# A change to a kernel

A Trainium2 kernel in raw Bass. Each change is traced through the code before it is run; then its result is given, and at the end why.

## The inputs

The reference program's inputs, by name, type and shape:

~~~text
dense_ctx: float32 [512, 16]
ids: int32 [512, 32]
tbl_0: float32 [125000, 32]
tbl_1: float32 [1250, 32]
tbl_2: float32 [12500, 32]
tbl_3: float32 [12500, 32]
tbl_4: float32 [12500, 32]
tbl_5: float32 [12500, 32]
tbl_6: float32 [1250, 32]
tbl_7: float32 [1250, 32]
tbl_8: float32 [125000, 32]
tbl_9: float32 [1000, 32]
tbl_10: float32 [1250, 32]
tbl_11: float32 [1250, 32]
tbl_12: float32 [1000, 32]
tbl_13: float32 [125000, 32]
tbl_14: float32 [125000, 32]
tbl_15: float32 [125000, 32]
tbl_16: float32 [1250, 32]
tbl_17: float32 [1250, 32]
tbl_18: float32 [125000, 32]
tbl_19: float32 [125000, 32]
tbl_20: float32 [1250, 32]
tbl_21: float32 [12500, 32]
tbl_22: float32 [1000, 32]
tbl_23: float32 [12500, 32]
tbl_24: float32 [12500, 32]
tbl_25: float32 [1250, 32]
tbl_26: float32 [1000, 32]
tbl_27: float32 [1000, 32]
tbl_28: float32 [1000, 32]
tbl_29: float32 [1250, 32]
tbl_30: float32 [1000, 32]
tbl_31: float32 [1000, 32]
W_top1: float32 [272, 512]
b_top1: float32 [512]
W_top2: float32 [512, 256]
b_top2: float32 [256]
W_top3: float32 [256, 1]
L0_rec_filter_0: float32 [1, 1024, 128]
L0_rec_filter_1: float32 [1, 4096, 128]
~~~

## The kernel

This version passes the check below.

~~~python
from contextlib import ExitStack
import concourse.bass as bass
from concourse import mybir
FP32 = mybir.dt.float32
FP32R = mybir.dt.float32r
INT32 = mybir.dt.int32
ALU = mybir.AluOpType
ACT = mybir.ActivationFunctionType
B, F, D = 512, 32, 32
N1 = N2 = 128
DENSE, H1, H2 = 16, 512, 256
P = 128
BLOCKS = B // P
DC = 4
COLS = DC * P
CPB = D // DC
CHUNKS = BLOCKS * CPB
HG = COLS // N2
GROUPS = F // HG
EACH = GROUPS // 2
SLOTS = DC * GROUPS
SHIFTS = F // 2
COPIES = P // F
UNROLL = 2
CPAIRS = DC // 2
TREE = 3
TOTALS = 4
DVE_PAIR = {0: 1, 4: 0, 8: 2, 12: 3, 16: 4}
PAIR_ORDER = list(DVE_PAIR.values())
PE_PRODUCT = {8: 1, 14: 2, 18: 3, 20: 0, 22: 4}
PRODUCT_ORDER = list(PE_PRODUCT.values())
ACT_HIGH16, DVE_LOW16 = 9, 12
ACT_HIGH, DVE_LOW, DVE_SUM = 25, 28, 0
ACT_X0 = 17
ACT_TURN, PE_TURN, ACT_TURNED = 4, 8, 13
DVE_Z1_HALF, DVE_Z1, DVE_Z2, PE_Z2, ACT_Z2 = 8, 12, 16, 22, 25
STEPS = 5
def dlrm_tower(nc, ids, tables, w0_ab, w0_ba, w0_half, w1, w_top1, b_top1, w_top2, b_top2, w_top3, dense_t,
               identity, parity, x0_dram, out):
    ctx = ExitStack()
    with ctx:
        def sb(name, shape, dt=FP32):
            return ctx.enter_context(nc.sbuf_tensor(name, shape, dt))
        def sem(name):
            return ctx.enter_context(nc.semaphore(name))
        ident = sb("ident", [P, P])
        ids_sb = sb("ids_sb", [P, BLOCKS, F], INT32)
        ids_next = sb("ids_next", [P, F], INT32)
        rows_next = sb("rows_next", [P, F, D])
        rows = sb("rows", [P, BLOCKS, F, D])
        x0 = [sb(f"x0_{i}", [P, F, DC]) for i in range(2)]
        turn_in = sb("turn_in", [P, DC * F])
        turned = sb("turned", [P, P])
        x4 = [sb(f"x4_{i}", [P, COLS]) for i in range(2)]
        shifts = [sb(f"shifts_{i}", [P, STEPS, COLS]) for i in range(2)]
        pair = [sb(f"pair_{i}", [P, COLS]) for i in range(3)]
        pair16 = sb("pair16", [P, COLS])
        pair16_hl = sb("pair16_hl", [P, COLS], FP32R)
        w0_sb = sb("w0_sb", [P, STEPS - 1, N1])
        w0_t = sb("w0_t", [P, STEPS - 1, N1])
        w0_half_sb = sb("w0_half_sb", [P, N1])
        w0_half_r = sb("w0_half_r", [P, N1], FP32R)
        w0_half_hl = sb("w0_half_hl", [P, N1], FP32R)
        parity_sb = sb("parity_sb", [P, 2])
        w1_sb = sb("w1_sb", [P, F, N2])
        w1_high = sb("w1_high", [P, F * N2], FP32R)
        w1_low = sb("w1_low", [P, F * N2], FP32R)
        cur_high = [sb(f"cur_high_{i}", [P, COLS], FP32R) for i in range(2)]
        cur_low = [sb(f"cur_low_{i}", [P, COLS], FP32R) for i in range(2)]
        sum1 = sb("sum1", [P, BLOCKS, DC, P])
        acc = sb("acc", [P, 4, 2, N2])
        parts = [[sb(f"parts_{i}{j}", [P, EACH * HG * N2]) for j in range(2)] for i in range(2)]
        half = sb("half", [P, 1024 + 512])
        left = [sb(f"left_{i}", [P, 2, 2, N2]) for i in range(TOTALS)]
        total = sb("total", [P, 2, N2])
        sum2 = sb("sum2", [P, BLOCKS, 2, N2])
        z2_rows = sb("z2_rows", [P, BLOCKS, N2])
        wt1 = sb("wt1", [P, 2, H1])
        wt1_dense = sb("wt1_dense", [DENSE, H1])
        wt2 = sb("wt2", [P, H1 // P, H2])
        wt3 = sb("wt3", [P, H2 // P])
        bt1 = sb("bt1", [P, H1 // P])
        bt2 = sb("bt2", [P, H2 // P])
        dense_sb = sb("dense_sb", [DENSE, B])
        z1 = sb("z1", [P, B])
        z1_half = sb("z1_half", [P, BLOCKS, 2, P])
        z2 = sb("z2", [P, B])
        free = w1_sb[:].rearrange("p h n -> p (h n)")
        a1 = free[:, 0:H1 // P * B].rearrange("p (k b) -> p k b", b=B)
        a2 = free[:, H1 // P * B:(H1 + H2) // P * B].rearrange("p (k b) -> p k b", b=B)
        y_sb = sb("y_sb", [1, B])
        bank = [ctx.enter_context(nc.psum_tensor(f"bank{i}", [P, COLS], FP32)) for i in range(8)]
        dve_bank, act_bank, cur_bank, turn_bank = bank[0:4], bank[4:6], bank[6], bank[7]
        a1_bank, a2_bank, y_bank = [cur_bank, act_bank[0], act_bank[1], dve_bank[0]], dve_bank[1:3], dve_bank[3]
        ids_in = sem("ids_in")
        w1_in = sem("w1_in")
        w0_in = sem("w0_in")
        top_in = sem("top_in")
        zeroed = sem("zeroed")
        w1_high_done = sem("w1_high_done")
        w1_low_done = sem("w1_low_done")
        w0_done = sem("w0_done")
        w0_half_high = sem("w0_half_high")
        gathered = sem("gathered")
        ids_moved = sem("ids_moved")
        rows_ready = sem("rows_ready")
        x0_ready = sem("x0_ready")
        turn_ready = sem("turn_ready")
        transposed = sem("transposed")
        turned_ready = sem("turned_ready")
        written = sem("written")
        loaded = sem("loaded")
        paired = sem("paired")
        high16 = sem("high16")
        low16 = sem("low16")
        multiplied = sem("multiplied")
        cur_high_ready = sem("cur_high_ready")
        cur_low_ready = sem("cur_low_ready")
        summed = sem("summed")
        for_dve = sem("for_dve")
        for_act = sem("for_act")
        mac = sem("mac")
        act_prod = sem("act_prod")
        tree = sem("tree")
        left_free = sem("left_free")
        folded = sem("folded")
        last_tree = sem("last_tree")
        z1_step = sem("z1_step")
        z2_step = sem("z2_step")
        z2_turned = sem("z2_turned")
        z2_ready = sem("z2_ready")
        top_product = sem("top_product")
        top_relu = sem("top_relu")
        y_ready = sem("y_ready")
        y_out = sem("y_out")
        block = ctx.enter_context(nc.Block())
        MACS = HG * EACH
        PAIRS = CHUNKS * CPAIRS
        WRITES, LOADS = 2, 1 + STEPS
        def wait(eng, semaphore, value):
            if not isinstance(value, int) or value > 0:
                eng.wait_ge(semaphore, value)
        def block_of(chunk):
            if isinstance(chunk, int):
                return chunk // CPB
            return (chunk >> (CPB.bit_length() - 1)).with_bounds(min_val=0, max_val=BLOCKS - 1)
        def in_block(chunk):
            if isinstance(chunk, int):
                return chunk % CPB
            return (chunk & (CPB - 1)).with_bounds(min_val=0, max_val=CPB - 1)
        def products_before(chunk, step):
            return (chunk - 1) * STEPS + PRODUCT_ORDER.index(step) + 1
        def body_loop(eng, body):
            body(0, True, False)
            with eng.Fori(1, CHUNKS // UNROLL - 1) as turn:
                body(turn * UNROLL, False, False)
            body(CHUNKS - UNROLL, False, True)
        @block.sync
        def _(sp):
            sp.dma_start(ids_sb[:], ids.rearrange("(k p) f -> p k f", p=P)).then_inc(ids_in, 16)
            sp.dma_start(ident[:], identity).then_inc(w0_in, 16)
            sp.dma_start(w0_sb[:], w0_ab).then_inc(w0_in, 16)
            sp.dma_start(w0_t[:], w0_ba).then_inc(w0_in, 16)
            sp.dma_start(w0_half_sb[:], w0_half).then_inc(w0_in, 16)
            sp.dma_start(parity_sb[:], parity).then_inc(w0_in, 16)
            sp.dma_start(w1_sb[:], w1.rearrange("(h m) n -> m h n", h=F)).then_inc(w1_in, 16)
            sp.dma_start(wt1[:], w_top1[0:2 * P, :].rearrange("(k p) n -> p k n", p=P)).then_inc(top_in, 16)
            sp.dma_start(wt1_dense[:], w_top1[2 * P:, :]).then_inc(top_in, 16)
            sp.dma_start(wt2[:], w_top2.rearrange("(k p) n -> p k n", p=P)).then_inc(top_in, 16)
            sp.dma_start(wt3[:], w_top3).then_inc(top_in, 16)
            sp.dma_start(bt1[:], b_top1).then_inc(top_in, 16)
            sp.dma_start(bt2[:], b_top2).then_inc(top_in, 16)
            sp.dma_start(dense_sb[:], dense_t).then_inc(top_in, 16)
            def shift_through_dram(c, u):
                sp.wait_ge(turned_ready, c + 1)
                wait(sp, loaded, (c - 1) * (LOADS * 16))
                to = x0_dram[u]
                for first_field, fields in ((0, F), (F, SHIFTS)):
                    if first_field > 0:
                        wait(sp, paired, (c - 1) * STEPS)
                    sp.dma_start(to[first_field:first_field + fields, :].rearrange("f (d b) -> (f d) b", d=DC),
                                 turned[0:fields * DC, :]).then_inc(written, 16)
                sp.wait_ge(written, (c + 1) * (WRITES * 16))
                def load(dst, first_field, field_step):
                    src = bass.AP(to.tensor, to.offset + first_field * COLS,
                                  [[COLS, F], [field_step * COLS, COPIES], [1, COLS]])
                    sp.dma_start(dst, src).then_inc(loaded, 16)
                load(x4[u][:], 0, 0)
                load(shifts[u][:, 0, :], SHIFTS, 0)
                for step in range(1, STEPS):
                    load(shifts[u][:, step, :], (step - 1) * COPIES, 1)
            shift_through_dram(0, 0)
            shift_through_dram(1, 1)
            def body(first_chunk, first, last):
                for u in range(UNROLL):
                    if not last:
                        shift_through_dram(first_chunk + u + 2, u)
            body_loop(sp, body)
            sp.wait_ge(y_ready, 1)
            sp.dma_start(out.rearrange("b o -> o b"), y_sb[:]).then_inc(y_out, 16)
            sp.wait_ge(y_out, 16)
        @block.gpsimd
        def _(pool):
            pool.wait_ge(ids_in, 16)
            for f in range(F):
                nc.gpsimd.indirect_dma_start(
                    out=rows[:, 0, f, :], out_offset=None, in_=tables[f],
                    in_offset=bass.IndirectOffsetOnAxis(ids_sb[:, 0, f:f + 1], 0)).then_inc(gathered, 16)
            def sum_parts(pair_no, t):
                tile = pair_no * 2 + t % 2
                src, width, at = parts[t // 2 % 2][t % 2], EACH * HG * N2 // 2, 0
                if t % 2 == 0:
                    pool.wait_ge(act_prod, (pair_no + 1) * (2 * EACH))
                    pool.wait_ge(mac, (pair_no + 1) * (2 * MACS))
                for level in range(TREE):
                    if level > 0:
                        pool.wait_ge(tree, tile * TREE + level)
                    if level == TREE - 1:
                        dst = left[t // 2 % TOTALS][:, t % 2, :, :].rearrange("p l n -> p (l n)")
                        pool.wait_ge(left_free, pair_no + 1)
                    else:
                        dst = half[:, at:at + width]
                    nc.gpsimd.tensor_tensor(dst, src[:, 0:width], src[:, width:2 * width],
                                            ALU.add).then_inc(tree, 1)
                    src, at, width = dst, at + width, width // 2
            tiles = CPB * DC
            rows_at = tiles - 2 * DC - 3
            EARLY = F * (tiles - 1 - rows_at) // tiles
            late = {t: [] for t in range(tiles)}
            for f in range(EARLY, F):
                late[(f - EARLY) * (rows_at - 1) // (F - EARLY)].append(f)
            for f in range(EARLY):
                late[rows_at + 1 + f * (tiles - 1 - rows_at) // EARLY].append(f)
            def gather(f):
                nc.gpsimd.indirect_dma_start(
                    out=rows_next[:, f, :], out_offset=None, in_=tables[f],
                    in_offset=bass.IndirectOffsetOnAxis(ids_next[:, f:f + 1], 0)).then_inc(gathered, 16)
            def fetch_ids(k):
                nc.gpsimd.tensor_copy(ids_next[:], ids_sb[:, bass.ds(k, 1), :].rearrange(
                    "p o f -> p (o f)")).then_inc(ids_moved, 1)
                pool.wait_ge(ids_moved, k)
            def block_body(k, next_block, one_after):
                for t in range(tiles if next_block else tiles - 1):
                    sum_parts(k * (tiles // 2) + t // 2, t)
                    if next_block and t == rows_at:
                        pool.wait_ge(gathered, (k + 2) * (F * 16))
                        nc.gpsimd.tensor_copy(
                            rows[:, bass.ds(k + 1, 1), :, :].rearrange("p o f d -> p (o f d)"),
                            rows_next[:].rearrange("p f d -> p (f d)")).then_inc(rows_ready, 1)
                        if one_after:
                            fetch_ids(k + 2)
                            pool.wait_ge(rows_ready, k + 2)
                    if (next_block and t < rows_at) or (one_after and t > rows_at):
                        for f in late[t]:
                            gather(f)
            pool.wait_ge(gathered, F * 16)
            nc.gpsimd.memset(half[:, 0:1], 0.0).then_inc(rows_ready, 1)
            fetch_ids(1)
            for f in range(EARLY):
                gather(f)
            with pool.Fori(0, BLOCKS - 2) as k:
                block_body(k, True, True)
            block_body(BLOCKS - 2, True, False)
            block_body(BLOCKS - 1, False, False)
        def rows_of(c):
            return rows[:, bass.ds(block_of(c), 1), :, bass.ds(in_block(c) * DC, DC)].rearrange("p o f d -> p (o f) d")
        def act_x0_waits(act, c):
            wait(act, act_prod, (c - 1) * (2 * EACH * CPAIRS))
            wait(act, mac, (c - 1) * (2 * MACS * CPAIRS))
        def act_x0(act, c, u):
            nc.scalar.copy(x0[u][:], rows_of(c)).then_inc(x0_ready, 1)
        def act_turn_waits(act, c):
            act.wait_ge(rows_ready, block_of(c) + 1)
            wait(act, transposed, c)
        def act_turn(act, c):
            nc.scalar.copy(turn_in[:].rearrange("p (f d) -> p f d", d=DC), rows_of(c)).then_inc(turn_ready, 1)
        def act_turned(act, c):
            act.wait_ge(transposed, c + 1)
            wait(act, written, c * (WRITES * 16))
            nc.scalar.copy(turned[:], turn_bank[:, 0:P]).then_inc(turned_ready, 1)
        def act_high16(act, c):
            act.wait_ge(paired, c * STEPS + PAIR_ORDER.index(0) + 1)
            wait(act, multiplied, products_before(c, 0))
            nc.scalar.copy(pair16_hl[:], pair16[:]).then_inc(high16, 1)
        def act_high(act, c, u):
            act.wait_ge(multiplied, (c + 1) * STEPS)
            wait(act, for_dve, (c - 1) * (2 * EACH * CPAIRS))
            nc.scalar.activation(cur_high[u][:], cur_bank[:], ACT.Relu).then_inc(cur_high_ready, 1)
        @block.scalar
        def _(act):
            act.wait_ge(w0_in, 5 * 16)
            nc.scalar.copy(w0_half_r[:], w0_half_sb[:]).then_inc(w0_half_high, 1)
            act.wait_ge(w1_in, 16)
            nc.scalar.copy(w1_high[:], w1_sb[:].rearrange("m h n -> m (h n)")).then_inc(w1_high_done, 1)
            act_turn_waits(act, 0)
            act_turn(act, 0)
            act_turned(act, 0)
            act_turn_waits(act, 1)
            act_turn(act, 1)
            act_turned(act, 1)
            act_x0(act, 0, 0)
            act_high16(act, 0)
            act_high(act, 0, 0)
            def body(first_chunk, first, last):
                for u in range(UNROLL):
                    c = first_chunk + u
                    for q in range(CPAIRS):
                        pair_no = c * CPAIRS + q
                        if q == 0:
                            act.wait_ge(x0_ready, c + 1)
                        wait(act, tree, (pair_no - 2) * (2 * TREE) + TREE + 1)
                        for e in range(EACH):
                            for ab in range(2):
                                slot = q * 2 * GROUPS + 4 * e + ab
                                if slot == ACT_X0 and not (last and u == UNROLL - 1):
                                    act_x0_waits(act, c + 1)
                                if slot == ACT_TURN and not last:
                                    act_turn_waits(act, c + 2)
                                act.wait_ge(for_act, (pair_no * EACH + e) * 2 + ab + 1)
                                for i in range(HG):
                                    h, at = 2 * e * HG + i, (e * HG + i) * N2
                                    ins = nc.scalar.activation(
                                        parts[q][ab][:, at:at + N2], act_bank[ab][:, i * N2:(i + 1) * N2],
                                        ACT.Copy, scale=x0[u][:, h, 2 * q + ab:2 * q + ab + 1])
                                ins.then_inc(act_prod, 1)
                                if slot == ACT_X0 and not (last and u == UNROLL - 1):
                                    act_x0(act, c + 1, 1 - u)
                                if slot == ACT_HIGH16 and not (last and u == UNROLL - 1):
                                    act_high16(act, c + 1)
                                if slot == ACT_HIGH and not (last and u == UNROLL - 1):
                                    act_high(act, c + 1, 1 - u)
                                if slot == ACT_TURN and not last:
                                    act_turn(act, c + 2)
                                if slot == ACT_TURNED and not last:
                                    act_turned(act, c + 2)
                                if slot == ACT_Z2 and last and u == UNROLL - 1:
                                    act.wait_ge(z2_turned, 1)
                                    nc.scalar.copy(z2[:, 0:B - P], turn_bank[:, 0:B - P]).then_inc(z2_ready, 1)
            body_loop(act, body)
            act.wait_ge(z2_turned, 2)
            nc.scalar.copy(z2[:, B - P:], turn_bank[:, B - P:]).then_inc(z2_ready, 1)
            act.wait_ge(top_in, 7 * 16)
            for i in range(H1 // P):
                act.wait_ge(top_product, i + 1)
                nc.scalar.activation(a1[:, i, :], a1_bank[i][:], ACT.Relu,
                                     bias=bt1[:, i:i + 1]).then_inc(top_relu, 1)
            for i in range(H2 // P):
                act.wait_ge(top_product, H1 // P + i + 1)
                nc.scalar.activation(a2[:, i, :], a2_bank[i][:], ACT.Relu,
                                     bias=bt2[:, i:i + 1]).then_inc(top_relu, 1)
            act.wait_ge(top_product, H1 // P + H2 // P + 1)
            nc.scalar.copy(y_sb[:], y_bank[0:1, :]).then_inc(y_ready, 1)
        def dve_pair(dve, c, u, step):
            dve.wait_ge(loaded, (c + 1) * (LOADS * 16))
            if step == 0:
                wait(dve, low16, c)
                wait(dve, high16, c)
                dst = pair16
            else:
                before = products_before(c + 1, 1) if step == 4 else products_before(c, {1: 4}.get(step, step))
                wait(dve, multiplied, before)
                dst = pair[step % 3]
            nc.vector.tensor_tensor(dst[:], shifts[u][:, step, :], x4[u][:], ALU.mult).then_inc(paired, 1)
        def dve_low16(dve, c):
            dve.wait_ge(high16, c + 1)
            nc.vector.tensor_tensor(pair16_hl[P // 2:, :], pair16[P // 2:, :], pair16_hl[P // 2:, :].bitcast(FP32),
                                    ALU.subtract).then_inc(low16, 1)
        def dve_low(dve, c, u):
            dve.wait_ge(cur_high_ready, c + 1)
            wait(dve, for_dve, (c - 1) * (2 * EACH * CPAIRS))
            nc.vector.scalar_tensor_tensor(
                out=cur_low[u][:], in0=cur_bank[:], scalar=0.0, in1=cur_high[u][:].bitcast(FP32),
                op0=ALU.max, op1=ALU.subtract).then_inc(cur_low_ready, 1)
        def dve_sum(dve, c):
            s1 = sum1[:, bass.ds(block_of(c), 1), :, :].rearrange("p o d b -> p (o d b)")
            wait(dve, summed, c)
            nc.vector.scalar_tensor_tensor(
                out=s1, in0=cur_bank[:], scalar=0.0, in1=s1, op0=ALU.max, op1=ALU.add).then_inc(summed, 1)
        def dve_z2(dve, first_block, end_block):
            dve.wait_ge(folded, end_block * (PAIRS // BLOCKS))
            n = slice(first_block, end_block)
            nc.vector.tensor_tensor(z2_rows[:, n, :], sum2[:, n, 0, :], sum2[:, n, 1, :], ALU.add).then_inc(z2_step, 1)
        def dve_fold(dve, pair_no, q4, k, tree_steps=None):
            dve.wait_ge(tree, (pair_no + 1) * (2 * TREE) if tree_steps is None else tree_steps)
            wait(dve, folded, pair_no)
            nc.vector.tensor_tensor(total[:], left[q4][:, :, 0, :], left[q4][:, :, 1, :],
                                    ALU.add).then_inc(left_free, 1)
            dve.wait_ge(left_free, pair_no + TOTALS + 1)
            s2 = sum2[:, bass.ds(k, 1), :, :].rearrange("p o t n -> p (o t n)")
            nc.vector.scalar_tensor_tensor(
                out=s2, in0=total[:].rearrange("p t n -> p (t n)"), scalar=0.0, in1=s2, op0=ALU.max,
                op1=ALU.add).then_inc(folded, 1)
        @block.vector
        def _(dve):
            nc.vector.memset(sum1[:], 0.0).then_inc(zeroed, 1)
            nc.vector.memset(sum2[:], 0.0).then_inc(zeroed, 1)
            nc.vector.memset(total[:], 0.0).then_inc(left_free, TOTALS)
            dve.wait_ge(w0_in, 5 * 16)
            nc.vector.tensor_tensor(w0_sb[:], w0_sb[:], w0_t[:], ALU.add).then_inc(w0_done, 1)
            dve.wait_ge(w0_half_high, 1)
            dve.wait_ge(w0_done, 1)
            nc.vector.tensor_scalar(w0_t[:, 0, :], w0_half_sb[:], parity_sb[:, 0:1], None, ALU.mult).then_inc(w0_done, 1)
            dve.wait_ge(w0_done, 2)
            nc.vector.scalar_tensor_tensor(
                out=w0_half_hl[:], in0=w0_half_r[:].bitcast(FP32), scalar=parity_sb[:, 1:2], in1=w0_t[:, 0, :],
                op0=ALU.mult, op1=ALU.add).then_inc(w0_done, 1)
            dve.wait_ge(w1_high_done, 1)
            nc.vector.tensor_tensor(w1_low[:], w1_sb[:].rearrange("m h n -> m (h n)"), w1_high[:].bitcast(FP32),
                                    ALU.subtract).then_inc(w1_low_done, 1)
            dve.wait_ge(zeroed, 2)
            for step in PAIR_ORDER:
                dve_pair(dve, 0, 0, step)
                if step == PAIR_ORDER[3]:
                    dve_low16(dve, 0)
            dve_low(dve, 0, 0)
            def body(first_chunk, first, last):
                for u in range(UNROLL):
                    c = first_chunk + u
                    for q in range(CPAIRS):
                        pair_no = c * CPAIRS + q
                        for e in range(EACH):
                            slot = q * 2 * GROUPS + 4 * e
                            if slot == DVE_SUM:
                                dve_sum(dve, c)
                            if e == (3, 1)[q] and not (first and u == 0):
                                dve_fold(dve, pair_no - CPAIRS, (u - 1) * CPAIRS % 4 + q, block_of(c - 1))
                            if not (last and u == UNROLL - 1):
                                if slot == DVE_LOW16:
                                    dve_low16(dve, c + 1)
                                if slot in DVE_PAIR:
                                    dve_pair(dve, c + 1, 1 - u, DVE_PAIR[slot])
                                if slot == DVE_LOW:
                                    dve_low(dve, c + 1, 1 - u)
                            elif slot == DVE_Z1_HALF:
                                dve.wait_ge(summed, CHUNKS)
                                nc.vector.tensor_tensor(z1_half[:], sum1[:, :, 0:2, :], sum1[:, :, 2:4, :],
                                                        ALU.add).then_inc(z1_step, 1)
                            elif slot == DVE_Z1:
                                dve.wait_ge(z1_step, 1)
                                nc.vector.tensor_tensor(z1[:].rearrange("p (k b) -> p k b", k=BLOCKS),
                                                        z1_half[:, :, 0, :], z1_half[:, :, 1, :],
                                                        ALU.add).then_inc(z1_step, 1)
                            elif slot == DVE_Z2:
                                dve_z2(dve, 0, BLOCKS - 1)
                            dve.wait_ge(for_dve, (pair_no * EACH + e + 1) * 2)
                            for n in range(e * HG, (e + 1) * HG):
                                for ab in range(2):
                                    i, h = n % HG, (2 * e + 1) * HG + n % HG
                                    before = dst = acc[:, u * CPAIRS + q, ab, :]
                                    if n == 0:
                                        before = parts[q][ab][:, 0:N2]
                                        dve.wait_ge(act_prod, pair_no * (2 * EACH) + ab + 1)
                                    else:
                                        dve.wait_ge(mac, pair_no * (2 * MACS) + 2 * n + ab - 1)
                                    if n == MACS - 1:
                                        dst = parts[q][ab][:, 0:N2]
                                    nc.vector.scalar_tensor_tensor(
                                        out=dst, in0=dve_bank[e % 2 * 2 + ab][:, i * N2:(i + 1) * N2],
                                        scalar=x0[u][:, h, 2 * q + ab:2 * q + ab + 1], in1=before, op0=ALU.mult,
                                        op1=ALU.add).then_inc(mac, 1)
            body_loop(dve, body)
            dve.wait_ge(act_prod, PAIRS * (2 * EACH))
            src, width = parts[CPAIRS - 1][1], EACH * HG * N2 // 2
            for level in range(TREE):
                if level == 0:
                    dve.wait_ge(mac, PAIRS * (2 * MACS))
                else:
                    dve.wait_ge(last_tree, level)
                dst = src[:, 0:width]
                if level == TREE - 1:
                    dst = left[(PAIRS - 1) % TOTALS][:, 1, :, :].rearrange("p l n -> p (l n)")
                nc.vector.tensor_tensor(dst, src[:, 0:width], src[:, width:2 * width], ALU.add).then_inc(last_tree, 1)
                width //= 2
                if level == 0:
                    dve_fold(dve, PAIRS - 2, (PAIRS - 2) % TOTALS, BLOCKS - 1)
            dve.wait_ge(last_tree, TREE)
            dve_fold(dve, PAIRS - 1, (PAIRS - 1) % TOTALS, BLOCKS - 1, tree_steps=PAIRS * (2 * TREE) - TREE)
            dve_z2(dve, BLOCKS - 1, BLOCKS)
        def pe_turn(pe, c):
            pe.wait_ge(turn_ready, c + 1)
            wait(pe, turned_ready, c)
            nc.tensor.transpose(turn_bank[:, 0:P], turn_in[:], ident[:]).then_inc(transposed, 1)
        def pe_product(pe, c, step):
            if step == PRODUCT_ORDER[0]:
                wait(pe, summed, c)
            if step == 0:
                pe.wait_ge(low16, c + 1)
                ins = nc.tensor.matmul(cur_bank[:], w0_half_hl[:], pair16_hl[:], start=False, stop=False)
            else:
                pe.wait_ge(paired, c * STEPS + PAIR_ORDER.index(step) + 1)
                ins = nc.tensor.matmul(cur_bank[:], w0_sb[:, step - 1, :], pair[step % 3][:],
                                       start=step == PRODUCT_ORDER[0], stop=step == PRODUCT_ORDER[-1])
            ins.then_inc(multiplied, 1)
        def pe_z2(pe, first_block, end_block):
            pe.wait_ge(z2_step, 1 if first_block == 0 else 2)
            for k in range(first_block, end_block):
                last = nc.tensor.transpose(turn_bank[:, k * P:(k + 1) * P], z2_rows[:, k, :], ident[:])
            last.then_inc(z2_turned, 1)
        @block.tensor
        def _(pe):
            pe.wait_ge(w0_in, 5 * 16)
            pe_turn(pe, 0)
            pe_turn(pe, 1)
            pe.wait_ge(w0_done, 3)
            for step in PRODUCT_ORDER:
                pe_product(pe, 0, step)
            pe.wait_ge(w1_low_done, 1)
            def body(first_chunk, first, last):
                for u in range(UNROLL):
                    c = first_chunk + u
                    for q in range(CPAIRS):
                        pair_no = c * CPAIRS + q
                        for g in range(GROUPS):
                            e = g // 2
                            for ab in range(2):
                                if g % 2 == 0:
                                    dst, ready = act_bank[ab], for_act
                                    wait(pe, act_prod, (pair_no * EACH + e - 1) * 2 + ab + 1)
                                else:
                                    dst, ready = dve_bank[e % 2 * 2 + ab], for_dve
                                    wait(pe, mac, (pair_no * EACH + e - 1) * (2 * HG))
                                t = 2 * q + ab
                                cols, fields = slice(t * P, (t + 1) * P), slice(g * COLS, (g + 1) * COLS)
                                slot = q * 2 * GROUPS + 2 * g + ab
                                if slot == 0:
                                    pe.wait_ge(cur_high_ready, c + 1)
                                nc.tensor.matmul(dst[:], cur_high[u][:, cols], w1_high[:, fields],
                                                 start=True, stop=False)
                                nc.tensor.matmul(dst[:], cur_high[u][:, cols], w1_low[:, fields],
                                                 start=False, stop=False)
                                if slot == 0:
                                    pe.wait_ge(cur_low_ready, c + 1)
                                nc.tensor.matmul(dst[:], cur_low[u][:, cols], w1_high[:, fields],
                                                 start=False, stop=True).then_inc(ready, 1)
                                if slot in PE_PRODUCT and not (last and u == UNROLL - 1):
                                    pe_product(pe, c + 1, PE_PRODUCT[slot])
                                if slot == PE_TURN and not last:
                                    pe_turn(pe, c + 2)
                                if slot == PE_Z2 and last and u == UNROLL - 1:
                                    pe_z2(pe, 0, BLOCKS - 1)
            body_loop(pe, body)
            pe.wait_ge(top_in, 7 * 16)
            pe.wait_ge(z1_step, 2)
            pe.wait_ge(act_prod, PAIRS * (2 * EACH))
            for i in range(H1 // P):
                n = slice(i * P, (i + 1) * P)
                if i == H1 // P - 1:
                    pe.wait_ge(mac, PAIRS * (2 * MACS) - 2 * HG)
                nc.tensor.matmul(a1_bank[i][:], wt1[:, 0, n], z1[:], start=True, stop=False)
                nc.tensor.matmul(a1_bank[i][:], wt1_dense[:, n], dense_sb[:], start=False, stop=False)
            pe_z2(pe, BLOCKS - 1, BLOCKS)
            pe.wait_ge(z2_ready, 2)
            for i in range(H1 // P):
                n = slice(i * P, (i + 1) * P)
                nc.tensor.matmul(a1_bank[i][:], wt1[:, 1, n], z2[:], start=False, stop=True).then_inc(top_product, 1)
            for i in range(H2 // P):
                for k in range(H1 // P):
                    if i == 0:
                        pe.wait_ge(top_relu, k + 1)
                    ins = nc.tensor.matmul(a2_bank[i][:], wt2[:, k, i * P:(i + 1) * P], a1[:, k, :],
                                           start=k == 0, stop=k == H1 // P - 1)
                ins.then_inc(top_product, 1)
            for k in range(H2 // P):
                pe.wait_ge(top_relu, H1 // P + k + 1)
                ins = nc.tensor.matmul(y_bank[0:1, :], wt3[:, k:k + 1], a2[:, k, :], start=k == 0,
                                       stop=k == H2 // P - 1)
            ins.then_inc(top_product, 1)
def kernel(**inputs):
    import numpy as np
    import concourse.bacc as bacc
    from concourse.bass_utils import run_bass_kernel_spmd
    f0 = np.asarray(inputs["L0_rec_filter_0"]).reshape(F, F, N1)
    h, shift = np.arange(F)[:, None], np.arange(SHIFTS)[None, :]
    partner = (h + shift) % F
    def by_step(w):
        w = w.reshape(F, STEPS - 1, COPIES, N1).transpose(0, 2, 1, 3)
        return np.ascontiguousarray(w.reshape(P, STEPS - 1, N1))
    back = f0[partner, h]
    back[:, 0] = 0
    low_h = np.arange(F) % SHIFTS
    both = np.stack([f0[low_h, low_h + SHIFTS]] * 2 + [f0[low_h + SHIFTS, low_h]] * 2, axis=1)
    odd = np.arange(P) % 2
    arrays = {
        "ids_dram": np.ascontiguousarray(inputs["ids"]),
        "w0_ab_dram": by_step(f0[h, partner]),
        "w0_ba_dram": by_step(back),
        "w0_half_dram": np.ascontiguousarray(both.reshape(P, N1)),
        "parity_dram": np.stack([odd, 1 - 2 * odd], axis=1).astype(np.float32),
        "w1_dram": np.asarray(inputs["L0_rec_filter_1"]).reshape(F * N1, N2),
        "w_top1_dram": np.asarray(inputs["W_top1"]),
        "b_top1_dram": np.ascontiguousarray(np.asarray(inputs["b_top1"]).reshape(H1 // P, P).T),
        "w_top2_dram": np.asarray(inputs["W_top2"]),
        "b_top2_dram": np.ascontiguousarray(np.asarray(inputs["b_top2"]).reshape(H2 // P, P).T),
        "w_top3_dram": np.ascontiguousarray(np.asarray(inputs["W_top3"]).reshape(H2 // P, P).T),
        "dense_dram": np.ascontiguousarray(np.asarray(inputs["dense_ctx"]).T),
        "identity_dram": np.eye(P, dtype=np.float32),
    }
    for f in range(F):
        arrays[f"table_{f}_dram"] = np.asarray(inputs[f"tbl_{f}"])
    nc = bacc.Bacc("TRN2", target_bir_lowering=False, num_devices=1)
    ap = {n: nc.dram_tensor(n, a.shape, mybir.dt.from_np(a.dtype), kind="ExternalInput").ap()
          for n, a in arrays.items()}
    out = nc.dram_tensor("y_dram", (B, 1), FP32, kind="ExternalOutput").ap()
    x0_dram = nc.dram_tensor("x0_scratch", (2, F + SHIFTS, COLS), FP32, kind="Internal").ap()
    dlrm_tower(nc, ap["ids_dram"], [ap[f"table_{f}_dram"] for f in range(F)], ap["w0_ab_dram"], ap["w0_ba_dram"],
               ap["w0_half_dram"], ap["w1_dram"], ap["w_top1_dram"], ap["b_top1_dram"], ap["w_top2_dram"],
               ap["b_top2_dram"], ap["w_top3_dram"], ap["dense_dram"], ap["identity_dram"], ap["parity_dram"],
               x0_dram, out)
    r = run_bass_kernel_spmd(nc, [arrays], core_ids=[0])
    return r.results[0]["y_dram"]
~~~

## The check

Each version is built for the chip and then run in the instruction-level simulator with its race detector on. The run must end, and the outputs must be finite and agree with the reference within bounds. A version can fail by a data race, a semaphore race, a deadlock, NaN or inf, wrong values, a read of memory that it has not written, or a refusal by the build. The simulator fills memory that was never written with NaN and refuses most reads of bytes that still belong to an earlier tile. The race detector takes semaphore waits and drains, with what follows from them, as order. Queue order serves between TensorE's matmuls and transposes, except in the row-tile case below; on another engine it does not order a compute instruction's write after an earlier compute instruction's read, whatever the distance. It also counts as data races, when nothing orders them, two engines on one PSUM bank and 32-partition quadrant, reads included; two matmuls from different row tiles of one tiling mode into one bank and quadrant; and two Pool instructions in which different Q7 cores both read or both write the same 16 partitions, the cores being counted from each operand's start partition. A wait on an engine's compute instruction covers its earlier compute instructions. Most reads of SBUF or PSUM bytes last written under another tensor's name are refused, padding included.

## Change 1, to the kernel above

~~~diff
--- before.py
+++ after.py
@@ -35,8 +35,10 @@
 ACT_TURN, PE_TURN, ACT_TURNED = 4, 8, 13
 DVE_Z1_HALF, DVE_Z1, DVE_Z2, PE_Z2, ACT_Z2 = 8, 12, 16, 22, 25
 STEPS = 5
+LAST_TABLES = 6
+WARM_UP = 16
 def dlrm_tower(nc, ids, tables, w0_ab, w0_ba, w0_half, w1, w_top1, b_top1, w_top2, b_top2, w_top3, dense_t,
-               identity, parity, x0_dram, out):
+               identity, parity, select, x0_dram, out):
     ctx = ExitStack()
     with ctx:
         def sb(name, shape, dt=FP32):
@@ -89,11 +91,16 @@
         a1 = free[:, 0:H1 // P * B].rearrange("p (k b) -> p k b", b=B)
         a2 = free[:, H1 // P * B:(H1 + H2) // P * B].rearrange("p (k b) -> p k b", b=B)
         y_sb = sb("y_sb", [1, B])
+        select_in = parts[0][0][0:F, 0:(1 + STEPS) * P]
+        select_sb = [t[0:F, 0:(1 + STEPS) // 2 * P] for t in (cur_high[0], cur_low[0])]
+        fields_high, fields_low = cur_high[1][0:F, :], cur_low[1][0:F, :]
         bank = [ctx.enter_context(nc.psum_tensor(f"bank{i}", [P, COLS], FP32)) for i in range(8)]
         dve_bank, act_bank, cur_bank, turn_bank = bank[0:4], bank[4:6], bank[6], bank[7]
+        fields_bank, select_bank = act_bank[0], [act_bank[1]] + dve_bank + [act_bank[0]]
         a1_bank, a2_bank, y_bank = [cur_bank, act_bank[0], act_bank[1], dve_bank[0]], dve_bank[1:3], dve_bank[3]
         ids_in = sem("ids_in")
         w1_in = sem("w1_in")
+        select_read = sem("select_read")
         w0_in = sem("w0_in")
         top_in = sem("top_in")
         zeroed = sem("zeroed")
@@ -101,6 +108,12 @@
         w1_low_done = sem("w1_low_done")
         w0_done = sem("w0_done")
         w0_half_high = sem("w0_half_high")
+        select_ready = sem("select_ready")
+        fields_turned = sem("fields_turned")
+        fields_split = sem("fields_split")
+        selected = sem("selected")
+        x4_copied = sem("x4_copied")
+        first_gathered = [sem("first_gathered"), sem("last_gathered")]
         gathered = sem("gathered")
         ids_moved = sem("ids_moved")
         rows_ready = sem("rows_ready")
@@ -158,6 +171,7 @@
         @block.sync
         def _(sp):
             sp.dma_start(ids_sb[:], ids.rearrange("(k p) f -> p k f", p=P)).then_inc(ids_in, 16)
+            sp.dma_start(select_in, select).then_inc(select_read, 16)
             sp.dma_start(ident[:], identity).then_inc(w0_in, 16)
             sp.dma_start(w0_sb[:], w0_ab).then_inc(w0_in, 16)
             sp.dma_start(w0_t[:], w0_ba).then_inc(w0_in, 16)
@@ -172,24 +186,23 @@
             sp.dma_start(bt2[:], b_top2).then_inc(top_in, 16)
             sp.dma_start(dense_sb[:], dense_t).then_inc(top_in, 16)
             def shift_through_dram(c, u):
-                sp.wait_ge(turned_ready, c + 1)
-                wait(sp, loaded, (c - 1) * (LOADS * 16))
+                sp.wait_ge(turned_ready, c)
                 to = x0_dram[u]
                 for first_field, fields in ((0, F), (F, SHIFTS)):
                     if first_field > 0:
                         wait(sp, paired, (c - 1) * STEPS)
                     sp.dma_start(to[first_field:first_field + fields, :].rearrange("f (d b) -> (f d) b", d=DC),
                                  turned[0:fields * DC, :]).then_inc(written, 16)
-                sp.wait_ge(written, (c + 1) * (WRITES * 16))
+                sp.wait_ge(written, c * (WRITES * 16))
                 def load(dst, first_field, field_step):
                     src = bass.AP(to.tensor, to.offset + first_field * COLS,
                                   [[COLS, F], [field_step * COLS, COPIES], [1, COLS]])
                     sp.dma_start(dst, src).then_inc(loaded, 16)
                 load(x4[u][:], 0, 0)
+                wait(sp, loaded, (c - 1) * (LOADS * 16))
                 load(shifts[u][:, 0, :], SHIFTS, 0)
                 for step in range(1, STEPS):
                     load(shifts[u][:, step, :], (step - 1) * COPIES, 1)
-            shift_through_dram(0, 0)
             shift_through_dram(1, 1)
             def body(first_chunk, first, last):
                 for u in range(UNROLL):
@@ -205,7 +218,8 @@
             for f in range(F):
                 nc.gpsimd.indirect_dma_start(
                     out=rows[:, 0, f, :], out_offset=None, in_=tables[f],
-                    in_offset=bass.IndirectOffsetOnAxis(ids_sb[:, 0, f:f + 1], 0)).then_inc(gathered, 16)
+                    in_offset=bass.IndirectOffsetOnAxis(ids_sb[:, 0, f:f + 1], 0)).then_inc(
+                        first_gathered[f >= F - LAST_TABLES], 16)
             def sum_parts(pair_no, t):
                 tile = pair_no * 2 + t % 2
                 src, width, at = parts[t // 2 % 2][t % 2], EACH * HG * N2 // 2, 0
@@ -243,7 +257,7 @@
                 for t in range(tiles if next_block else tiles - 1):
                     sum_parts(k * (tiles // 2) + t // 2, t)
                     if next_block and t == rows_at:
-                        pool.wait_ge(gathered, (k + 2) * (F * 16))
+                        pool.wait_ge(gathered, (k + 1) * (F * 16))
                         nc.gpsimd.tensor_copy(
                             rows[:, bass.ds(k + 1, 1), :, :].rearrange("p o f d -> p (o f d)"),
                             rows_next[:].rearrange("p f d -> p (f d)")).then_inc(rows_ready, 1)
@@ -253,7 +267,8 @@
                     if (next_block and t < rows_at) or (one_after and t > rows_at):
                         for f in late[t]:
                             gather(f)
-            pool.wait_ge(gathered, F * 16)
+            pool.wait_ge(first_gathered[0], (F - LAST_TABLES) * 16)
+            pool.wait_ge(first_gathered[1], LAST_TABLES * 16)
             nc.gpsimd.memset(half[:, 0:1], 0.0).then_inc(rows_ready, 1)
             fetch_ids(1)
             for f in range(EARLY):
@@ -271,12 +286,12 @@
             nc.scalar.copy(x0[u][:], rows_of(c)).then_inc(x0_ready, 1)
         def act_turn_waits(act, c):
             act.wait_ge(rows_ready, block_of(c) + 1)
-            wait(act, transposed, c)
+            wait(act, transposed, c - 1)
         def act_turn(act, c):
             nc.scalar.copy(turn_in[:].rearrange("p (f d) -> p f d", d=DC), rows_of(c)).then_inc(turn_ready, 1)
         def act_turned(act, c):
-            act.wait_ge(transposed, c + 1)
-            wait(act, written, c * (WRITES * 16))
+            act.wait_ge(transposed, c)
+            wait(act, written, (c - 1) * (WRITES * 16))
             nc.scalar.copy(turned[:], turn_bank[:, 0:P]).then_inc(turned_ready, 1)
         def act_high16(act, c):
             act.wait_ge(paired, c * STEPS + PAIR_ORDER.index(0) + 1)
@@ -288,16 +303,21 @@
             nc.scalar.activation(cur_high[u][:], cur_bank[:], ACT.Relu).then_inc(cur_high_ready, 1)
         @block.scalar
         def _(act):
+            act.wait_ge(select_read, 16)
+            for i, dst in enumerate(select_sb):
+                width = (1 + STEPS) // 2 * P
+                nc.scalar.copy(dst, select_in[:, i * width:(i + 1) * width]).then_inc(select_ready, 1)
             act.wait_ge(w0_in, 5 * 16)
             nc.scalar.copy(w0_half_r[:], w0_half_sb[:]).then_inc(w0_half_high, 1)
             act.wait_ge(w1_in, 16)
             nc.scalar.copy(w1_high[:], w1_sb[:].rearrange("m h n -> m (h n)")).then_inc(w1_high_done, 1)
-            act_turn_waits(act, 0)
-            act_turn(act, 0)
-            act_turned(act, 0)
             act_turn_waits(act, 1)
             act_turn(act, 1)
+            act.wait_ge(fields_turned, 1)
+            nc.scalar.copy(fields_high, fields_bank[0:F, :]).then_inc(fields_split, 1)
             act_turned(act, 1)
+            act.wait_ge(selected, 1)
+            nc.scalar.copy(x4[0][:], select_bank[0][:]).then_inc(x4_copied, 1)
             act_x0(act, 0, 0)
             act_high16(act, 0)
             act_high(act, 0, 0)
@@ -351,7 +371,14 @@
             act.wait_ge(top_product, H1 // P + H2 // P + 1)
             nc.scalar.copy(y_sb[:], y_bank[0:1, :]).then_inc(y_ready, 1)
         def dve_pair(dve, c, u, step):
-            dve.wait_ge(loaded, (c + 1) * (LOADS * 16))
+            shifted = shifts[u][:, step, :]
+            if isinstance(c, int) and c == 0:
+                i = PAIR_ORDER.index(step) + 1
+                dve.wait_ge(selected, 1 + i)
+                dve.wait_ge(x4_copied, 1)
+                shifted = select_bank[i][:]
+            else:
+                dve.wait_ge(loaded, c * (LOADS * 16))
             if step == 0:
                 wait(dve, low16, c)
                 wait(dve, high16, c)
@@ -360,7 +387,7 @@
                 before = products_before(c + 1, 1) if step == 4 else products_before(c, {1: 4}.get(step, step))
                 wait(dve, multiplied, before)
                 dst = pair[step % 3]
-            nc.vector.tensor_tensor(dst[:], shifts[u][:, step, :], x4[u][:], ALU.mult).then_inc(paired, 1)
+            nc.vector.tensor_tensor(dst[:], shifted, x4[u][:], ALU.mult).then_inc(paired, 1)
         def dve_low16(dve, c):
             dve.wait_ge(high16, c + 1)
             nc.vector.tensor_tensor(pair16_hl[P // 2:, :], pair16[P // 2:, :], pair16_hl[P // 2:, :].bitcast(FP32),
@@ -408,6 +435,9 @@
             nc.vector.tensor_tensor(w1_low[:], w1_sb[:].rearrange("m h n -> m (h n)"), w1_high[:].bitcast(FP32),
                                     ALU.subtract).then_inc(w1_low_done, 1)
             dve.wait_ge(zeroed, 2)
+            dve.wait_ge(fields_split, 1)
+            nc.vector.tensor_tensor(fields_low, fields_bank[0:F, :], fields_high.bitcast(FP32),
+                                    ALU.subtract).then_inc(fields_split, 1)
             for step in PAIR_ORDER:
                 dve_pair(dve, 0, 0, step)
                 if step == PAIR_ORDER[3]:
@@ -477,8 +507,8 @@
             dve_fold(dve, PAIRS - 1, (PAIRS - 1) % TOTALS, BLOCKS - 1, tree_steps=PAIRS * (2 * TREE) - TREE)
             dve_z2(dve, BLOCKS - 1, BLOCKS)
         def pe_turn(pe, c):
-            pe.wait_ge(turn_ready, c + 1)
-            wait(pe, turned_ready, c)
+            pe.wait_ge(turn_ready, c)
+            wait(pe, turned_ready, c - 1)
             nc.tensor.transpose(turn_bank[:, 0:P], turn_in[:], ident[:]).then_inc(transposed, 1)
         def pe_product(pe, c, step):
             if step == PRODUCT_ORDER[0]:
@@ -499,12 +529,25 @@
         @block.tensor
         def _(pe):
             pe.wait_ge(w0_in, 5 * 16)
-            pe_turn(pe, 0)
+            pe.wait_ge(w0_done, 3)
+            pe.wait_ge(w1_low_done, 1)
+            pe.wait_ge(first_gathered[0], (F - LAST_TABLES) * 16)
+            for _ in range(WARM_UP):
+                nc.tensor.matmul(cur_bank[:], w1_high[:, 0:P], w1_high[:, 0:COLS], start=True, stop=True)
+            pe.wait_ge(rows_ready, 1)
+            for d in range(DC):
+                ins = nc.tensor.transpose(fields_bank[0:F, d * P:(d + 1) * P], rows[:, 0, :, d], ident[:])
+            ins.then_inc(fields_turned, 1)
             pe_turn(pe, 1)
-            pe.wait_ge(w0_done, 3)
+            pe.wait_ge(select_ready, 2)
+            pe.wait_ge(fields_split, 2)
+            for i, step in enumerate([-1] + PAIR_ORDER):
+                at = (1 + step) % 3 * P
+                pick = select_sb[(1 + step) // 3][:, at:at + P]
+                nc.tensor.matmul(select_bank[i][:], pick, fields_high, start=True, stop=False)
+                nc.tensor.matmul(select_bank[i][:], pick, fields_low, start=False, stop=True).then_inc(selected, 1)
             for step in PRODUCT_ORDER:
                 pe_product(pe, 0, step)
-            pe.wait_ge(w1_low_done, 1)
             def body(first_chunk, first, last):
                 for u in range(UNROLL):
                     c = first_chunk + u
@@ -580,11 +623,15 @@
     low_h = np.arange(F) % SHIFTS
     both = np.stack([f0[low_h, low_h + SHIFTS]] * 2 + [f0[low_h + SHIFTS, low_h]] * 2, axis=1)
     odd = np.arange(P) % 2
+    copy = np.arange(COPIES)[None, :]
+    picked = [h + 0 * copy, h + SHIFTS + 0 * copy] + [h + step * COPIES + copy for step in range(STEPS - 1)]
+    select = np.arange(F)[:, None] == np.concatenate([p.ravel() % F for p in picked])[None, :]
     arrays = {
         "ids_dram": np.ascontiguousarray(inputs["ids"]),
         "w0_ab_dram": by_step(f0[h, partner]),
         "w0_ba_dram": by_step(back),
         "w0_half_dram": np.ascontiguousarray(both.reshape(P, N1)),
+        "select_dram": select.astype(np.float32),
         "parity_dram": np.stack([odd, 1 - 2 * odd], axis=1).astype(np.float32),
         "w1_dram": np.asarray(inputs["L0_rec_filter_1"]).reshape(F * N1, N2),
         "w_top1_dram": np.asarray(inputs["W_top1"]),
@@ -605,6 +652,6 @@
     dlrm_tower(nc, ap["ids_dram"], [ap[f"table_{f}_dram"] for f in range(F)], ap["w0_ab_dram"], ap["w0_ba_dram"],
                ap["w0_half_dram"], ap["w1_dram"], ap["w_top1_dram"], ap["b_top1_dram"], ap["w_top2_dram"],
                ap["b_top2_dram"], ap["w_top3_dram"], ap["dense_dram"], ap["identity_dram"], ap["parity_dram"],
-               x0_dram, out)
+               ap["select_dram"], x0_dram, out)
     r = run_bass_kernel_spmd(nc, [arrays], core_ids=[0])
     return r.results[0]["y_dram"]
~~~

### Trace

1. Hunks in order.
- Constants `LAST_TABLES = 6`, `WARM_UP = 16`; new argument `select`.
- Aliases: `select_in` in `parts[0][0][0:32, 0:768]`; `select_sb` in `cur_high[0]`, `cur_low[0]` `[0:32, 0:384]`; `fields_high/low` in `cur_high[1]`, `cur_low[1]`; `fields_bank` = bank4; `select_bank` = banks 5,0,1,2,3,4.
- New semaphores.
- SP: loads `select_in`; chunk 0 dropped; counts lowered by one chunk; the `loaded` wait moves from the top to after `load(x4[u][:], 0, 0)`.
- Pool: first gathers split over `first_gathered`; `gathered` lowered.
- ACT: `transposed`, `written` lowered; copies of select, `fields_high`, `x4[0]`; chunk-0 turn removed.
- DVE: chunk 0 pairs read `select_bank`; `fields_low`.
- PE: warm-up into bank6, four transposes into bank4, twelve select matmuls.
- Host: `select` of shape [32, 768].

2. Legality. `rows[:, 0, :, d]` is [128, 32] fp32 with step 32; the transpose output is [32, 128] fp32 in bank4. The select matmul has `pick` [32, 128] and `fields_high` [32, 512], both FP32R from partition 0, output [128, 512], one bank. `fields_low` and the chunk-0 `dve_pair` each take one PSUM input. The aliases are slices of existing tensors, so names stay and no space is added.

3. Pool counts. 26 gathers give `first_gathered[0]` = 416, 6 give 96; both waited in full before the `rows_ready` memset. `gathered` now counts only `rows_next`: block k=0 waits 512 = 32 gathers for block 1; k=2 waits 1536. PE's transposes follow `pe.wait_ge(rows_ready, 1)`; `act_x0(act, 0, 0)` follows `act_turn_waits(act, 1)`, which waits `rows_ready >= 1`.

4. Turn counts. The first turn is c=1: `turn_ready >= 1`, `transposed` becomes 1, `act_turned(1)` waits `transposed >= 1`, `written >= 0` skipped, SP waits `turned_ready >= 1`. For c=2: ACT waits `transposed >= 1` before refilling `turn_in`, `written >= 32` before refilling `turned`; PE waits `turned_ready >= 1`. For c=31: `transposed >= 31`, `written >= 960`, SP `written >= 992` = 31×32. All reachable.

5. Prologue cycle? ACT: `act_turn(1)`, then `fields_turned`. PE: transposes, `fields_turned`, then `pe_turn(1)` on `turn_ready`. ACT gives `fields_split` 1, DVE gives 2, PE issues selects. `w0_done` 3 and `w1_low_done` come from DVE before its `fields_split` wait. DVE pairs in order 1,0,2,3,4 wait `selected` 2..6; step 4 waits `products_before(1, 1)` = 1, which PE gives after `paired >= 1`. No cycle.

6. PSUM banks in the prologue. Bank4: ACT read, then DVE read behind `fields_split >= 1`, then PE rewrite (i=5) behind `fields_split >= 2`. Bank5: ACT reads behind `selected >= 1`; PE rewrites it in the body behind `cur_high_ready >= 1`, a later ACT instruction. Banks 0–3 and 4 are read by DVE pairs; PE's body at slot 0 writes bank4 after `pe_product(0, 4)` waited `paired >= 5`, which covers all five. Bank6 warm-up precedes a `start=True` product on the same engine.

7. SBUF aliases. `act_high(0)` overwrites `cur_high[0]` behind `multiplied >= 5`, a PE instruction later than the selects. `dve_low(0)` waits `cur_high_ready >= 1`, so it follows too. `cur_high[1]` is written behind `multiplied >= 10`. `select_in` is read by ACT's first copies and `parts[0][0]` is rewritten by ACT behind `x0_ready >= 1`, a later ACT instruction; the wait covers the earlier reads. `x4[0]` from ACT is read behind `x4_copied`; SP reloads it at c=2 behind `paired >= 5`.

8. Values. Column p = f×4+copy of block j. `step=-1` picks block 0, field f, matching `load(x4, 0, 0)`. Step 0 picks block 1, f+16. Step 1 picks block 2, f+copy; step 2 gives `at = 0` in `select_sb[1]`, block 3, f+4+copy, matching `(step - 1) * COPIES`. Columns are d×128+b in both paths. High plus low restores the field value through a 0/1 matrix.

9. Does the DRAM slot write still follow the loads that read it? The top `loaded` wait is gone. c=1 loads from `x0_dram[1]`; c=3 writes it. At c=2, `wait(sp, loaded, 96)` is passed before c=3 is issued, so SP has waited on c=1's loads. For c=31 the wait at c=30, `loaded >= 29×96`, covers c=29. That hazard is ordered if the wait value means what it is meant to; step 10 tests this.

10. What can meet `wait(sp, loaded, (c - 1) * (LOADS * 16))`? `LOADS` = 6, 96 per chunk.
- c=1: wait 0, skipped; six loads, total 96.
- c=2: `load(x4[0])` is issued first and adds 16 to `loaded`; then SP waits `>= 96`. Before that load SP waited `turned_ready >= 2`, `paired >= 5`, `written >= 64`.
- `paired >= 5` is chunk 0's five pairs, which now wait `selected` and `x4_copied`, not `loaded`.
- `turned_ready >= 2`: `act_turned(2)` sits at slot 13 of chunk 0 behind `for_act` of slot 13. PE waits `mac` at g=5 for `(0 + 2 - 1) × 8` = 8, DVE's macs of e=0, which follow `dve_pair(1, ...)` at slot 0 and its `loaded >= 96`. Slot 10 (g=5) precedes slot 12/13 on PE. So c=1's loads have completed, through that chain, before `turned_ready` reaches 2. The suspicion that c=2's x4 load could fill the 96 is closed: SP's `turned_ready >= 2` follows DVE's `loaded >= 96`.

11. The same for a middle and last trip. Chunk c is turned during chunk c−2's body. At slot 0 of that body DVE runs `dve_pair(c - 1)` with `loaded >= (c - 1) × 96`. Slot 13 is g=6, ab=1; g=5 has e=2 and waits `mac >= (pair_no × 4 + 1) × 8`, the e=0 macs of this pair, issued on DVE after that wait. For c=16: DVE waits 1440, SP issues x4(16) only afterwards. For c=31: 2880. So at any time only one chunk's six loads are outstanding against its threshold, and DVE's wait of c×96 needs all six. The moved SP wait is already satisfied when reached.

12. Overwrites of `shifts[u]` and `x4[u]` at c follow `paired >= (c - 1) × 5`, chunks 0..c−2, the last reader of slot u. `written`: two writes per chunk, the next pair issued after SP's own wait. ACT waits `(c - 1) × 32` before `turned_ready` c, so chunk c's writes cannot fill it. `w0_in` keeps five DMAs, 80.

13. Removed waits. `act_x0(0)` lost nothing needed (step 3). `w1_low_done` and `w0_done` moved earlier on PE. The warm-up reads `w1_high`, covered through `w1_low_done`, which follows `w1_high_done`. Row tiles: select matmuls use rows 0–31 only, one row tile; transposes into bank4 and the later select into it are separated by `fields_split >= 2`.

14. Weighing. No fault was found. The riskiest new access is the x4 load ahead of the `loaded` wait, closed by `sp.wait_ge(turned_ready, c)` through PE's `mac` wait and DVE's `loaded` wait; next is the bank4 reuse, closed by `fields_split >= 2` and `paired >= 5`. Residual risk lies in builder checks on the strided 32-column transpose and the FP32R K=32 matmul, which the printed lines do not settle. The forecast is a pass.

Verdict before the run: it passes the check (chance of passing: 77 in 100).

### Result

The version passed the check.

## Why change 1 passed

A near version failed with a semaphore race:

~~~text
SemaphoreRace: PE (I-3855) waits for semaphore $115 gathered >= 416, which can be met by Pool (I-159) (incremented it to 16), Pool (I-162) (incremented it to 32), Pool (I-165) (incremented it to 48), Pool (I-168) (incremented it to 64), Pool (I-171) (incremented it to 80), Pool (I-174) (incremented it to 96), Pool (I-177) (incremented it to 112), Pool (I-180) (incremented it to 128), Pool (I-183) (incremented it to 144), Pool (I-186) (incremented it to 160), Pool (I-189) (incremented it to 176), Pool (I-192) (incremented it to 192), Pool (I-195) (incremented it to 208), Pool (I-198) (incremented it to 224), Pool (I-201) (incremented it to 240), Pool (I-204) (incremented it to 256), Pool (I-2 [cut]
~~~

From that version to this one (the hunks that bear on the fault; 2 others are left out):

~~~diff
--- before.py
+++ after.py
@@ -36,4 +36,5 @@
 DVE_Z1_HALF, DVE_Z1, DVE_Z2, PE_Z2, ACT_Z2 = 8, 12, 16, 22, 25
 STEPS = 5
+LAST_TABLES = 6
 WARM_UP = 16
 def dlrm_tower(nc, ids, tables, w0_ab, w0_ba, w0_half, w1, w_top1, b_top1, w_top2, b_top2, w_top3, dense_t,
@@ -113,4 +114,5 @@
         selected = sem("selected")
         x4_copied = sem("x4_copied")
+        first_gathered = [sem("first_gathered"), sem("last_gathered")]
         gathered = sem("gathered")
         ids_moved = sem("ids_moved")
@@ -217,5 +219,6 @@
                 nc.gpsimd.indirect_dma_start(
                     out=rows[:, 0, f, :], out_offset=None, in_=tables[f],
-                    in_offset=bass.IndirectOffsetOnAxis(ids_sb[:, 0, f:f + 1], 0)).then_inc(gathered, 16)
+                    in_offset=bass.IndirectOffsetOnAxis(ids_sb[:, 0, f:f + 1], 0)).then_inc(
+                        first_gathered[f >= F - LAST_TABLES], 16)
             def sum_parts(pair_no, t):
                 tile = pair_no * 2 + t % 2
@@ -255,5 +258,5 @@
                     sum_parts(k * (tiles // 2) + t // 2, t)
                     if next_block and t == rows_at:
-                        pool.wait_ge(gathered, (k + 2) * (F * 16))
+                        pool.wait_ge(gathered, (k + 1) * (F * 16))
                         nc.gpsimd.tensor_copy(
                             rows[:, bass.ds(k + 1, 1), :, :].rearrange("p o f d -> p (o f d)"),
@@ -265,5 +268,6 @@
                         for f in late[t]:
                             gather(f)
-            pool.wait_ge(gathered, F * 16)
+            pool.wait_ge(first_gathered[0], (F - LAST_TABLES) * 16)
+            pool.wait_ge(first_gathered[1], LAST_TABLES * 16)
             nc.gpsimd.memset(half[:, 0:1], 0.0).then_inc(rows_ready, 1)
             fetch_ids(1)
@@ -528,5 +532,5 @@
             pe.wait_ge(w0_done, 3)
             pe.wait_ge(w1_low_done, 1)
-            pe.wait_ge(gathered, (F - 6) * 16)
+            pe.wait_ge(first_gathered[0], (F - LAST_TABLES) * 16)
             for _ in range(WARM_UP):
                 nc.tensor.matmul(cur_bank[:], w1_high[:, 0:P], w1_high[:, 0:COLS], start=True, stop=True)
~~~

The most fragile place is the wait that times the warm-up, `pe.wait_ge(first_gathered[0], (F - LAST_TABLES) * 16)`. It holds because the first gathers increment `first_gathered[f >= F - LAST_TABLES]`. Only 26 gathers feed `first_gathered[0]`, so 26 × 16 = 416 is its full and final count.

The near version had `pe.wait_ge(gathered, (F - 6) * 16)` while all 32 first gathers, 512 in total, shared `gathered`. The message names this: I-3855 waits for `gathered >= 416`, and different Pool increments can meet it.

The rule comes from the check and the message: a wait must not be satisfiable by an increment it does not count, unless that increment is ordered after the wait or after the increments it counts. The Trainium skill, "DMA: Bandwidth & Descriptors", agrees: DMAs in flight on one semaphore can fill each other's count. The two differ in grain. The message shows steps of 16, while the skill has each of 16 engines post 1.

In the original kernel `pool.wait_ge(gathered, F * 16)` asked for the full 512 before any further gather was issued. After the split, `gathered` counts only `rows_next` gathers, and `(k + 1) * (F * 16)` is again the full outstanding count.

The warm-up reads only `w1_high`, and the transposes wait on `rows_ready`. The near race therefore likely moves timing rather than data on a chip (not run).

The trace in hindsight. Step 3 held the deciding count: 26 gathers give 416, 6 give 96, and `gathered` is waited at 512 and 1536. It applied that count only to Pool's waits and never quoted PE's wait on `first_gathered[0]`, the line whose earlier form failed. Step 14 ranked other accesses as riskiest and left this wait unnamed. Step 14's open doubts, the strided 32-column transpose and the FP32R matmul with 32 rows, rested on builder behaviour that is not printed. The result settles that both build and give values within bounds in the simulator; on the chip they are not run.

To carry over. When a change adds a wait meant to fire partway through a batch of DMAs, even one that only times a warm-up, check that its value equals the full count of every DMA on that semaphore, save those ordered after the wait or after the increments it counts. List every engine that waits on it, not only the issuing one.
